# A change to a kernel

A Trainium2 kernel in Tile. Each change is traced through the code before it is run; then its result is given, and at the end why.

## The inputs

The reference program's inputs, by name, type and shape:

~~~text
x: float32 [2, 512, 256]
ctx_1024: float32 [2, 1024, 256]
mask_BxS2_if0: int32 [2, 1024]
g_xattn: float32 [4]
g_ffn: float32 [4]
L0_xattn_Wk: float32 [256, 256]
L0_xattn_bk: float32 [256]
L0_xattn_Wv: float32 [256, 256]
L0_xattn_bv: float32 [256]
L0_xattn_Wq: float32 [256, 256]
L0_xattn_bq: float32 [256]
L0_xattn_Woff: float32 [80, 256]
L0_xattn_boff: float32 [80]
L0_xattn_Wo: float32 [256, 256]
L0_xattn_bo: float32 [256]
L0_ffn_rhs: float32 [256, 256]
L1_xattn_Wq: float32 [16, 256, 8]
L1_xattn_Wk: float32 [16, 256, 8]
L1_xattn_Wv: float32 [16, 256, 8]
L1_xattn_Wo: float32 [128, 256]
L1_ffn_Wg: float32 [256, 8]
L1_ffn_bg: float32 [8]
L1_ffn_W1: float32 [8, 256, 1024]
L1_ffn_W2: float32 [8, 1024, 256]
L2_xattn_Wq: float32 [256, 256]
L2_xattn_bq: float32 [256]
L2_xattn_Wk: float32 [256, 256]
L2_xattn_bk: float32 [256]
L2_xattn_Wv: float32 [256, 256]
L2_xattn_bv: float32 [256]
L2_xattn_Wo: float32 [256, 256]
L2_xattn_bo: float32 [256]
L2_ffn_w1_w: float32 [1024, 256]
L2_ffn_w1_s: float32 [1024]
L2_ffn_w2_w: float32 [1024, 256]
L2_ffn_w2_s: float32 [1024]
L2_ffn_h1_w: float32 [1024, 1024]
L2_ffn_h1_s: float32 [1024]
L2_ffn_h2_w: float32 [1024, 1024]
L2_ffn_h2_s: float32 [1024]
L2_ffn_w3_w: float32 [256, 1024]
L2_ffn_w3_s: float32 [256]
L3_xattn_Wq: float32 [256, 32]
L3_xattn_bq: float32 [32]
L3_xattn_Wk: float32 [256, 32]
L3_xattn_bk: float32 [32]
L3_xattn_Wv: float32 [256, 32]
L3_xattn_bv: float32 [32]
L3_xattn_Wo: float32 [32, 256]
L3_xattn_bo: float32 [256]
L3_ffn_W_r: float32 [256, 256]
L3_ffn_W_k: float32 [256, 256]
L3_ffn_W_v: float32 [256, 256]
L3_ffn_mu_r: float32 [256]
L3_ffn_mu_k: float32 [256]
~~~

## The kernel

This version passes the check below. Parts that the changes do not touch are left out, as marked.

~~~python
from contextlib import ExitStack
import numpy as np
import concourse.bacc as bacc
import concourse.bass as bass
import concourse.tile as tile
from concourse import mybir
from concourse.bass import ts
from concourse.bass_utils import run_bass_kernel_spmd
from concourse.masks import make_identity
from concourse._compat import with_exitstack
F32 = mybir.dt.float32
I32 = mybir.dt.int32
BF16 = mybir.dt.bfloat16
AF = mybir.ActivationFunctionType
ALU = mybir.AluOpType
AX = mybir.AxisListType
P = 128
B, S, D = 2, 512, 256
M = 1024
T = B * S
NB = T // P
BPB = S // P
DC = D // P
NH0, NK, HD0 = 16, 5, 16
NSMP = NH0 * NK
# ... lines 26 to 31 stand in the diff
    "g": 8, "bq0": 256, "boff": 80, "bo0": 256, "bg": 8,
    "bv2": 512, "bo2": 256, "w3s": 256, "bv3": 256, "bo3": 256,
}
COLS = {
    "bk0": 2, "bv0": 2, "bq0": 2, "heads": 64, "bk1": 4, "bq2": 4, "bk2": 4, "w1s": 8, "w2s": 8, "h1s": 8, "h2s": 8,
    "bq3": 2, "bk3": 2, "mur": 2, "muk": 2,
}
def _offsets(sizes):
    at, out = 0, {}
    for name, n in sizes.items():
        out[name] = slice(at, at + n)
        at += n
    return out, at
ROW_AT, NROW = _offsets(ROWS)
COL_AT, NCOL = _offsets(COLS)
def ts_(i, n):
    return slice(i * n, (i + 1) * n)
def _bc(ap, shape):
    return ap.broadcast_to(shape)
class _Net:
    def __init__(self, ctx: ExitStack, tc: tile.TileContext, d, out):
        self.tc, self.nc, self.d, self.out = tc, tc.nc, d, out
        pool = lambda name, bufs, **k: ctx.enter_context(tc.tile_pool(name=name, bufs=bufs, **k))
        self.const = pool("const", 1)
        self.ctx = ctx
        self.hp = pool("hp", 1)
        self.wk = pool("wk", 2)
        self.sm = pool("sm", 3)
        self.pss = pool("pss", 2, space=bass.MemoryType.PSUM)
        self.ps1 = pool("ps1", 4, space=bass.MemoryType.PSUM)
        self.dram = pool("dram", 1, space=bass.MemoryType.DRAM)
        self.flip = 0
    def after_layer_0(self):
        self.big = self.ctx.enter_context(self.tc.tile_pool(name="big", bufs=1))
    def wide(self, name):
        return lambda shape: self.big.tile(shape, F32, tag="wide", name=name, bufs=4)
    def copy(self, out, in_):
        self.flip ^= 1
        if self.flip:
            self.nc.scalar.copy(out, in_)
        else:
            self.nc.vector.tensor_copy(out, in_)
    def row(self, name):
        return self.rows[:, ROW_AT[name]]
# ... lines 76 to 81 left out
    def setup(self):
        nc, d = self.nc, self.d
        self.x = self.const.tile([P, NB, D], F32, name="x")
        xv = d["x"].rearrange("(n p) f -> p n f", p=P)
        self.ctxT = self.const.tile([P, DC, B, M + 1], F32, name="ctxT")
        for dc in range(DC):
            nc.sync.dma_start(
                self.ctxT[:, dc, :, :M], d["ctxT"][ts(dc, P)].rearrange("p (b m) -> p b m", b=B)
            )
        self.rows = self.const.tile([P, NROW], F32, name="rows")
        nc.scalar.dma_start(self.rows, d["rows"].partition_broadcast(P))
        self.cols = self.const.tile([P, NCOL], F32, name="cols")
        nc.scalar.dma_start(self.cols, d["cols"])
        for b in range(B):
            nc.scalar.dma_start(self.x[:, ts(b, BPB)], xv[:, ts(b, BPB)])
        nc.vector.memset(self.ctxT[:, :, :, M : M + 1], 0.0)
        self.ident = self.const.tile([P, P], F32, name="ident")
        make_identity(nc, self.ident)
        self.identb = self.const.tile([P, P], BF16, name="identb")
        nc.vector.tensor_copy(self.identb, self.ident)
        self.ones = self.const.tile([P, P], F32, name="ones")
        nc.vector.memset(self.ones, 1.0)
        self.tg = self.const.tile([P, 8], F32, name="tg")
        nc.scalar.activation(self.tg, self.row("g"), AF.Tanh)
    def statistics(self):
        nc = self.nc
        st = self.sm.tile([P, NB, 6], F32, tag="st", name="st")
        mv = self.sm.tile([P, NB, 2], F32, tag="mv", name="mv")
        for n in range(NB):
            nc.vector.bn_stats(st[:, n, :], self.x[:, n, :])
            nc.vector.bn_aggr(mv[:, n, :], st[:, n, :])
        rs = self.sm.tile([P, NB], F32, tag="rs", name="rs")
        nc.vector.tensor_scalar(rs, mv[:, :, 1], LN_EPS, None, ALU.add)
        nc.scalar.activation(rs, rs, AF.Sqrt)
        nc.vector.reciprocal(rs, rs)
        return mv[:, :, 0], rs
    def normalized(self, n, stats):
        mean, rs = stats
        h = self.wk.tile([P, D], F32, tag="h", name="h", bufs=2)
        self.nc.vector.tensor_scalar(
            h, self.x[:, n, :], mean[:, n : n + 1], rs[:, n : n + 1], ALU.subtract, ALU.mult
        )
        return h
    def norm_transposed(self):
        stats = self.statistics()
        hT = self.hp.tile([P, DC, T], F32, tag="hT", name="hT")
        for n2 in range(NB // 2):
            tp = self.ps1.tile([P, DC, 2, P], F32, tag="one", name="tp")
            for k in range(2):
                h = self.normalized(2 * n2 + k, stats)
                for dc in range(DC):
                    self.nc.tensor.transpose(tp[:, dc, k, :], h[:, ts(dc, P)], self.ident)
            self.copy(hT[:, :, ts(n2, 2 * P)], tp.rearrange("p c k t -> p c (k t)"))
        return hT
    def residual(self, n, ps, gate, bias=None):
        nc = self.nc
        if bias is not None:
            t = self.wk.tile([P, D], F32, tag="res", name="res")
            nc.vector.tensor_tensor(t, ps, self.row(bias), ALU.add)
            ps = t
        nc.vector.scalar_tensor_tensor(
            self.x[:, n, :], ps, self.tg[:, gate : gate + 1], self.x[:, n, :], ALU.mult, ALU.add
        )
    def project_out(self, n, o, width, w, gate, bank, bias=None):
# ... lines 146 to 148 left out
        tp = bank(DC * P).rearrange("p (c t) -> p c t", c=DC)
        for c in range(ncc):
            nc.tensor.transpose(tp[:cp, c, :], o[:, c * cp : (c + 1) * cp], self.ident)
        oT = self.wk.tile([P, DC, P], F32, tag="oT", name="oT")
        self.copy(oT[:cp, :ncc, :], tp[:cp, :ncc, :])
        ps = bank(D)
# ... lines 155 to 159 left out
    def sampled_attention(self):
        nc, tc = self.nc, self.tc
        with ExitStack() as ctx:
            lp = ctx.enter_context(tc.tile_pool(name="l0", bufs=1))
# ... lines 164 to 168 left out
            hT = self.norm_transposed()
            with tc.tile_pool(name="l0w", bufs=1) as wp:
                self.window_attention(wp, hT, wq, m, bad)
            flag = nc.values_load(bad[0:1, 0:1], min_val=0, max_val=1)
# ... lines 173 to 175 left out
                ps = self.ps1.tile([P, D], F32, tag="one", name="pso0")
# ... lines 177 to 182 left out
    def window_attention(self, lp, hT, wq, m, bad):
        nc, tc = self.nc, self.tc
        W = 8
        wk = self.weight("wkT0", D, D, lp, "wk")
        wv = self.weight("wvT0", D, D, lp, "wv")
# ... lines 188 to 193 left out
        edge = self.ps1.tile([P, 2, DC, B, 7], F32, tag="one", name="edge")
        for i, (to, w, bias) in enumerate(((KW, wk, "bk0"), (VW, wv, "bv0"))):
            for c in range(DC):
                for b in range(B):
                    ps = self.ps1.tile([P, S], F32, tag="one", name="pkv")
# ... lines 199 to 221 left out
            ps = self.pss.tile([P, T], F32, tag="sc", name="pqT")
# ... lines 223 to 232 left out
        for b in range(B):
            ps = [self.ps1.tile([P, S], F32, tag="one", name=f"ps0{w4}") for w4 in range(2)]
            for c in range(DC):
                for w4 in range(2):
                    pr = [lp.tile([P, 2, S], F32, tag="pr", bufs=5, name="pr") for _ in range(2)]
# ... lines 238 to 250 left out
        with tc.tile_pool(name="loc", bufs=1) as tp:
# ... lines 252 to 254 left out
        by_token = [
            self.pss.tile([P, BPB, 2, 4, 32], F32, tag="sc", name="s0") for _ in range(B)
# ... lines 257 to 266 left out
        for b in range(B):
            self.window_weights(lp, b, by_token[b], hat, A)
            tp = self.ps1.tile([P, BPB, P], F32, tag="one", name="tpA")
# ... lines 270 to 274 left out
        for b in range(B):
            for c in range(DC):
                acc = self.ps1.tile([P, S], F32, tag="one", name="acc")
                for t in range(4):
                    odd, r0 = t // 2, 2 * (t % 2)
                    pw = self.pss.tile([P, 2, S], F32, tag="sc", name="pw0")
# ... lines 281 to 286 left out
                    pv = lp.tile([P, 2, S], F32, tag="pr", bufs=5, name="pv0")
# ... lines 288 to 299 left out
    def outside(self, lp, m, pos, bad):
        nc = self.nc
        NS = NB * NSMP
# ... lines 303 to 318 left out
        ps = self.ps1.tile([P, 1], F32, tag="one", name="pcnt")
        nc.tensor.matmul(ps, lhsT=self.ones, rhs=cnt, start=True, stop=True)
        nc.vector.tensor_scalar(bad, ps, float(P * NS), None, ALU.is_lt)
    def hats(self, lp, m, pos):
        nc = self.nc
        NS = NB * NSMP
# ... lines 325 to 327 left out
        nc.scalar.activation(hat, hat, AF.Relu, bias=self.ones[:, 0:1], scale=-1.0)
# ... lines 329 to 336 left out
    def window_weights(self, lp, b, s, hat, A):
        nc = self.nc
        N5 = BPB * NSMP
        sh = [P, BPB, NH0, NK]
        dims = lambda x: x.rearrange("p (n h k) -> p n h k", h=NH0, k=NK)
        new = lambda name, n: lp.tile([P, n], F32, tag=name, name=name, bufs=2)
        h = [dims(hat[:, j, b * N5 : (b + 1) * N5]) for j in range(4)]
        sc, t = new("sc0", N5), new("sc1", N5)
        sw = s.rearrange("p n a w h -> p n (a w) h")
        for j in range(4):
            to = sc if j == 0 else t
# ... lines 348 to 353 left out
        mx = new("mx0", N5 // NK)
        flat = [P, N5 // NK, NK]
        nc.vector.tensor_reduce(mx, by_head(sc), AX.X, ALU.max)
        nc.vector.tensor_tensor(by_head(sc), by_head(sc), _bc(mx.unsqueeze(2), flat), ALU.subtract)
        nc.scalar.activation(sc, sc, AF.Exp, scale=0.5 * HD0**-0.5)
# ... lines 359 to 369 left out
    def gathered_attention(self, hT, wq, m):
        nc, tc = self.nc, self.tc
        with ExitStack() as ctx:
            lp = ctx.enter_context(tc.tile_pool(name="l0g", bufs=1))
# ... lines 374 to 378 left out
            for b in range(B):
                for j in range(M // P):
                    ps = self.pss.tile([P, 2, 512], F32, tag="sc", name="pkv")
# ... lines 382 to 390 left out
                    kv = lp.tile([P, NH0, 2, 32], F32, tag="kv", bufs=2, name="kv")
# ... lines 392 to 404 left out
                ps = self.ps1.tile([P, D], F32, tag="one", name="pq")
# ... lines 406 to 412 left out
            HB = NH0 // 2
            HS = HB * NK
            for n in range(NB):
                o = lp.tile([P, D], F32, tag="o", name="o0", bufs=2)
                for hb in range(2):
                    g = lp.tile([P, HS, 64], F32, tag="g", name="g", bufs=2)
                    c0 = n * NSMP + hb * HS
                    for c in range(HS):
                        nc.gpsimd.indirect_dma_start(
                            out=g[:, c, :],
                            out_offset=None,
                            in_=table[:, :],
                            in_offset=bass.IndirectOffsetOnAxis(
# ... lines 426 to 432 left out
                tp = self.ps1.tile([P, DC, P], F32, tag="one", name="tpg")
# ... lines 434 to 436 left out
    def locations(self, lp, tp, qT, woff, m):
        nc, d = self.nc, self.d
        NS = NB * NSMP
# ... lines 440 to 445 left out
        pm = self.ps1.tile([P, B], F32, tag="one", name="pm")
# ... lines 447 to 455 left out
        nc.gpsimd.iota(
            ii, pattern=[[0, B], [P, BPB], [0, NH0], [1, NK]], base=-(NK + 1) // 2,
            channel_multiplier=1,
# ... lines 459 to 463 left out
            ps = self.ps1.tile([P, NSMP], F32, tag="one", name="poff")
# ... lines 465 to 489 left out
        for b in range(B):
            sl = ts(b, NS // B)
            q = tp.tile([P, NS // B], F32, tag="lq", bufs=2, name="q2")
# ... lines 493 to 496 left out
        nc.vector.tensor_scalar(m, m, float(M) / float(M - 1), -0.5, ALU.mult, ALU.add)
        return pos
    def neighbours(self, tp, m):
        nc = self.nc
        NS = NB * NSMP
        row = tp.tile([P, NS], F32, name="row")
        nc.vector.tensor_scalar(row, m, -0.5, MAGIC, ALU.add, ALU.add)
        nc.vector.tensor_scalar(row, row, MAGIC, 0.0, ALU.subtract, ALU.max)
        nc.vector.tensor_scalar(row, row, float(M - 2), None, ALU.min)
        nc.vector.tensor_tensor(m, m, row, ALU.subtract)
        wa = tp.tile([P, NS], F32, name="wa")
        wb = tp.tile([P, NS], F32, name="wb")
        for w, at in ((wa, 0.0), (wb, -1.0)):
# ... lines 510 to 513 left out
        bi = tp.tile([P, NS], I32, tag="lt", bufs=2, name="bi")
        nc.gpsimd.iota(
            bi, pattern=[[M * NH0, B], [0, BPB], [1, NH0], [0, NK]], base=0, channel_multiplier=0
        )
        bf = tp.tile([P, NS], F32, tag="lt", bufs=2, name="bf")
        nc.vector.tensor_copy(bf, bi)
        idx = tp.tile([P, NS], I32, name="idx")
        nc.vector.scalar_tensor_tensor(idx, row, float(NH0), bf, ALU.mult, ALU.add)
        return wa, wb, idx
    def sampled_block(self, l2, g, wa, wb, q, o, HB, HS):
        nc = self.nc
        kv = l2.tile([P, HS, 32], F32, tag="kvi", name="kvi")
        kw = l2.tile([P, HS, 32], F32, tag="kwi", name="kwi")
        sh = [P, HS, 32]
        nc.vector.tensor_tensor(kv, g[:, :, 0:32], _bc(wa.unsqueeze(2), sh), ALU.mult)
        nc.vector.tensor_tensor(kw, g[:, :, 32:64], _bc(wb.unsqueeze(2), sh), ALU.mult)
        nc.vector.tensor_tensor(kv, kv, kw, ALU.add)
        pr = l2.tile([P, HB, NK, HD0], F32, tag="pr", name="pr")
        nc.vector.tensor_tensor(
            pr,
            kv[:, :, 0:HD0].rearrange("p (h k) f -> p h k f", k=NK),
            _bc(q.rearrange("p (h f) -> p h f", f=HD0).unsqueeze(2), [P, HB, NK, HD0]),
            ALU.mult,
        )
        sc = self.sm.tile([P, HB, NK], F32, tag="sc0", name="sc0")
        nc.vector.tensor_reduce(sc, pr, AX.X, ALU.add)
        mx = self.sm.tile([P, HB], F32, tag="mx0", name="mx0")
        nc.vector.tensor_reduce(mx, sc, AX.X, ALU.max)
        nc.vector.tensor_tensor(sc, sc, _bc(mx.unsqueeze(2), [P, HB, NK]), ALU.subtract)
        nc.scalar.activation(sc, sc, AF.Exp, scale=HD0**-0.5)
        nc.vector.tensor_reduce(mx, sc, AX.X, ALU.add)
        nc.vector.reciprocal(mx, mx)
        nc.vector.tensor_tensor(sc, sc, _bc(mx.unsqueeze(2), [P, HB, NK]), ALU.mult)
        nc.vector.tensor_tensor(
            pr.rearrange("p h k f -> p (h k) f"),
            kv[:, :, HD0:32],
            _bc(sc.rearrange("p h k -> p (h k)").unsqueeze(2), [P, HS, HD0]),
            ALU.mult,
        )
        nc.vector.tensor_reduce(
            o.rearrange("p (h f) -> p h f", f=HD0),
            pr.rearrange("p h k f -> p h f k"),
            AX.X,
            ALU.add,
        )
    def int8_ffn(self, gate):
        nc = self.nc
        with ExitStack():
            lp = lambda shape, dt, name: self.big.tile(shape, dt, tag="e", name=name, bufs=4)
            rT = self.weight("rhsT", D, D, self.big, "q")
            am = self.sm.tile([P, DC], F32, tag="am", name="am")
            nc.vector.tensor_reduce(am, rT, AX.X, ALU.max, apply_absolute_value=True)
            nc.vector.tensor_scalar(am, am, 1e-12, None, ALU.max)
            ra = self.sm.tile([P, DC], F32, tag="ra", name="ra")
            nc.vector.tensor_scalar(ra, am, 1.0 / 127.0, None, ALU.mult)
            rr = self.sm.tile([P, DC], F32, tag="rr", name="rr")
# ... lines 570 to 573 left out
            tp = self.ps1.tile([P, DC, D], BF16, tag="one", name="tpr")
            for c in range(DC):
                for k in range(DC):
                    nc.tensor.transpose(tp[:, k, ts(c, P)], rq[:, c, ts(k, P)], self.identb)
            rw = lp([P, DC, D], BF16, "rw")
            nc.vector.tensor_copy(rw, tp)
            dg = lp([P, DC, P], F32, "dg")
            ps = self.ps1.tile([P, D], F32, tag="one", name="prs")
            for c in range(DC):
                nc.vector.tensor_scalar(dg[:, c, :], self.ident, ra[:, c : c + 1], None, ALU.mult)
                nc.tensor.matmul(
                    ps[:, ts(c, P)], lhsT=self.ones, rhs=dg[:, c, :], start=True, stop=True
                )
            rsb = lp([P, D], F32, "rsb")
            nc.vector.tensor_copy(rsb, ps)
            stats = self.statistics()
            for n in range(NB):
                h = self.normalized(n, stats)
                la = self.sm.tile([P, 1], F32, tag="la", name="la")
                nc.vector.tensor_reduce(la, h, AX.X, ALU.max, apply_absolute_value=True)
                nc.vector.tensor_scalar(la, la, 1e-12, 1.0 / 127.0, ALU.max, ALU.mult)
                lr = self.sm.tile([P, 1], F32, tag="lr", name="lr")
                nc.vector.reciprocal(lr, la)
                hq = self.wk.tile([P, D], BF16, tag="hq", name="hq")
                self.quantize(hq, h, lr)
# ... lines 599 to 605 stand in the diff
                    nc.tensor.matmul(
                        ps, lhsT=hqT[:, c, :], rhs=rw[:, c, :], start=(c == 0), stop=(c == DC - 1)
                    )
                t = self.wk.tile([P, D], F32, tag="res", name="ti8")
                nc.vector.scalar_tensor_tensor(
                    t, ps, la, rsb, ALU.mult, ALU.mult
                )
                self.residual(n, t, gate)
    def quantize(self, out, in_, inv):
        nc = self.nc
        t = self.wk.tile([P, D], F32, tag="qt", name="qt")
        nc.vector.tensor_scalar(t, in_, inv, MAGIC, ALU.mult, ALU.add)
        nc.vector.tensor_scalar(out, t, MAGIC, None, ALU.subtract)
    def keys_values(self, name, H, HD, bv=None):
        nc = self.nc
        G = H // 4
# ... lines 622 to 627 stand in the diff
                ps = self.pss.tile([P, M], F32, tag="sc", name="pk")
                for dc in range(DC):
                    for t in range(2):
                        nc.tensor.matmul(
                            ps[:, ts(t, 512)], lhsT=wk[:, dc, ts(c, P)],
                            rhs=self.ctxT[:, dc, b, ts(t, 512)],
                            start=(dc == 0), stop=(dc == DC - 1),
                        )
# ... lines 636 to 659 stand in the diff
        HV = H * HD
        G = H // 4
        rows = min(HV, P)
        nch = HV // rows
        wq = self.weight(f"{name}_wq", D, G * P, self.wk, "wproj")
        wo = self.wk.tile([P, DC, D], F32, tag="wo", name="wo", bufs=1)
        nc.sync.dma_start(
            wo[:rows, :nch, :], self.d[f"{name}_wo"].rearrange("(c p) n -> p c n", c=nch)
        )
        hT = self.norm_transposed()
        QT = self.big.tile([P, G, T], F32, tag="q", name="QT")
        for c in range(G):
            ps = self.pss.tile([P, T], F32, tag="sc", name="pQ")
            for dc in range(DC):
                for t in range(2):
                    nc.tensor.matmul(
                        ps[:, ts(t, 512)], lhsT=wq[:, dc, ts(c, P)], rhs=hT[:, dc, ts(t, 512)],
                        start=(dc == 0), stop=(dc == DC - 1),
                    )
            if bq is not None:
# ... lines 680 to 682 left out
            else:
                self.copy(QT[:, c, :], ps)
        nms = [
            self.sm.tile([P, BPB, 4, 32], F32, tag=f"nms{k}", name=f"nms{k}", bufs=1)
# ... lines 687 to 690 left out
        groups = [(b, g) for b in range(B) for g in range(G)]
        N = len(groups)
        NU = 4 * BPB
# ... lines 694 to 696 left out
        banks = [self.ps1.tile([P, S], F32, tag="one", name=f"bank{k}") for k in range(4)]
# ... lines 698 to 700 left out
        def largest(u):
# ... lines 702 to 704 left out
            if s == 0:
                part[n] = self.sm.tile([P, BPB, 2, 4], F32, tag="part", name="part", bufs=2)
            sc = self.pss.tile([P, 2, 512], F32, tag="sc", name="scores")
            for i in range(2):
                r = 32 * (2 * pair + i)
                nc.tensor.matmul(
                    sc[:, i, :], lhsT=QT[r : r + 32, g, (b * BPB + k) * P : (b * BPB + k + 1) * P],
                    rhs=KT[g][r : r + 32, b, ts(half, 512)], start=True, stop=True,
                )
            nc.vector.tensor_reduce(
                part[n][:, k, half, 2 * pair : 2 * pair + 2], sc, AX.X, ALU.max, negate=True
            )
        def augment(n):
            b, g = groups[n]
            nm = nms[n % 2]
            nc.vector.tensor_tensor(
                nm[:, :, :, HD], part[n][:, :, 0, :], part[n][:, :, 1, :], ALU.min
            )
            tp = bank(S)
            for k in range(BPB):
                nc.tensor.transpose(
                    tp[:, ts(k, P)], nm[:, k].rearrange("p h f -> p (h f)"), self.ident
                )
            qa = self.wk.tile([P, S], F32, tag="qa", name="qa")
            nc.vector.tensor_tensor(qa, tp, QT[:, g, ts(b, S)], ALU.add)
            augmented[n] = qa
# ... lines 731 to 739 left out
        def values(n, j, e):
            b, g = groups[n]
            po = bank(S)
            for h in range(4):
                nc.tensor.matmul(
                    po[32 * h : 32 * h + 32, :], lhsT=V[b][:, j, ts(4 * g + h, 32)],
                    rhs=e[:, h, :], start=True, stop=True,
                )
            if j == 0:
                part["oT"] = self.big.tile([P, S], F32, tag="avT", name="avT", bufs=2)
                nc.scalar.copy(part["oT"], po)
            else:
                t = self.big.tile([P, S], F32, tag="avj", name="avj", bufs=2)
                nc.scalar.copy(t, po)
                nc.gpsimd.tensor_tensor(part["oT"], part["oT"], t, ALU.add)
        def divided(n):
            b, g = groups[n]
            oT = part["oT"]
            if g == 0:
                out[b] = self.wk.tile([P, BPB, HV], F32, tag="o4", name="o4", bufs=1)
            tp = bank(BPB * P).rearrange("p (k h f) -> p k h f", k=BPB, h=4)
            for k in range(BPB):
                nc.tensor.transpose(
                    tp[:, k].rearrange("p h f -> p (h f)"), oT[:, ts(k, P)], self.ident
                )
            rc = self.sm.tile([P, BPB, 4], F32, tag="rc", name="rc", bufs=2)
            nc.vector.reciprocal(rc, tp[:, :, :, HD])
            nc.vector.tensor_tensor(
                out[b][:, :, 4 * HD * g : 4 * HD * (g + 1)].rearrange(
                    "p k (h f) -> p k h f", f=HD
                ),
                tp[:, :, :, :HD],
                _bc(rc.unsqueeze(3), [P, BPB, 4, HD]),
                ALU.mult,
            )
        def finished(b, k):
            self.project_out(b * BPB + k, out[b][:, k, :], HV, wo, gate, bank, bo)
# ... lines 777 to 783 left out
        def up_to(u):
            nonlocal ahead
            while ahead < min(u, N * NU):
                largest(ahead)
                ahead += 1
                if ahead % NU == 0:
                    later.append([2, augment, ahead // NU - 1])
                yield
        for _ in up_to(LEAD):
            run_later()
        for n in range(N):
            for s in range(NU):
                run_later()
                for _ in up_to(n * NU + s + 1 + LEAD):
                    pass
                j = s // 2
                if s % 2 == 0:
                    e = self.big.tile([P, 4, S], F32, tag="e", name="e", bufs=4)
                for h in (2, 3) if s % 2 == 0 else (0, 1):
                    exponentials(n, j, h, e)
                if s % 2 == 1:
                    later.append([LAG, values, n, j, e])
                    if s == NU - 1:
                        later.append([LAG + 2, divided, n])
                        b, g = groups[n]
                        if g == G - 1:
                            for k in range(BPB):
# ... lines 811 to 817 stand in the diff
            w1 = self.wide("w1e")([P, DC, HID])
            nc.sync.dma_start(w1, d["W1"][e].rearrange("(c p) n -> p c n", p=P))
            w2 = self.wide("w2e")([P, HC, D])
# ... lines 821 to 827 stand in the diff
                nc.tensor.matmul(
                    ps[:, n, :], lhsT=hT[:, dc, ts(n, P)], rhs=wg[:, dc, :],
# ... lines 830 to 836 stand in the diff
        nc.vector.tensor_tensor(p, p, _bc(r.unsqueeze(2), sh), ALU.subtract)
        nc.scalar.activation(p, p, AF.Exp)
# ... lines 839 to 891 stand in the diff
        w2 = self.weight("w2T", D, HID, self.big, "wide", bufs=4)
        hT = self.norm_transposed()
        def pairs(name):
            t = [
                self.big.tile([P, 2, T], F32, tag="e", name=f"{name}{k}", bufs=4)
                for k in range(HC // 2)
            ]
            return lambda c, at: t[c // 2][:, c % 2, at]
        def halves(name):
            t = [self.big.tile([P, HC, 512], F32, tag=f"v{k}", name=f"{name}{k}") for k in range(2)]
            return lambda c, at: t[at.start // 512][:, c, at.start % 512 : at.start % 512 + at.stop - at.start]
        h1 = pairs("hid1")
        for oc in range(HC):
            pa = self.pss.tile([P, T], F32, tag="sc", name="pa")
            pb = self.pss.tile([P, T], F32, tag="sc", name="pb")
            for ps, w in ((pa, w1), (pb, w2)):
                for dc in range(DC):
                    for t in range(2):
                        nc.tensor.matmul(
                            ps[:, ts(t, 512)], lhsT=w[:, dc, ts(oc, P)], rhs=hT[:, dc, ts(t, 512)],
                            start=(dc == 0), stop=(dc == DC - 1),
                        )
            si = self.wk.tile([P, T], F32, tag="e", name="si")
            nc.scalar.activation(si, pa, AF.Silu, scale=self.col("w1s")[:, oc : oc + 1])
            for t in range(2):
                nc.vector.scalar_tensor_tensor(
                    h1(oc, ts_(t, 512)), pb[:, ts(t, 512)], self.col("w2s")[:, oc : oc + 1],
# ... lines 919 to 921 left out
        self.gelu_layer("h1T", "h1s", h1, h2)
        h3 = pairs("hid3")
        self.gelu_layer("h2T", "h2s", h2, h3)
        w3 = self.weight("w3T", HID, D, self.big, "wide", bufs=4)
        for n in range(NB):
            ps = self.ps1.tile([P, D], F32, tag="one", name="pw3")
            for c in range(HC):
                nc.tensor.matmul(
                    ps, lhsT=h3(c, ts_(n, P)), rhs=w3[:, c, :], start=(c == 0), stop=(c == HC - 1)
                )
            t = self.wk.tile([P, D], F32, tag="res", name="tw3")
            nc.vector.tensor_tensor(t, ps, self.row("w3s"), ALU.mult)
            self.residual(n, t, gate)
    def gelu_layer(self, name, scale, src, dst):
        nc = self.nc
        OW = 2 * P
        for og in range(HID // OW):
            w = self.wide("wg_h")([P, HC, OW])
# ... lines 940 to 942 left out
            for k in range(2):
                oc = 2 * og + k
                ps = self.pss.tile([P, T], F32, tag="sc", name="pg")
                for c in range(HC):
                    for t in range(2):
                        nc.tensor.matmul(
                            ps[:, ts(t, 512)], lhsT=w[:, c, ts(k, P)], rhs=src(c, ts_(t, 512)),
                            start=(c == 0), stop=(c == HC - 1),
# ... lines 951 to 956 left out
    def channel_mix_ffn(self, gate, done):
        nc = self.nc
        wr = self.weight("wrT", D, D, self.big, "wide", bufs=4)
        wkk = self.weight("wkT", D, D, self.big, "wide", bufs=4)
        wv = self.weight("wvT", D, D, self.big, "wide", bufs=4)
        om = self.sm.tile([P, 2 * DC], F32, tag="om", name="om", bufs=1)
        nc.vector.tensor_scalar(om[:, :DC], self.col("mur"), -1.0, 1.0, ALU.mult, ALU.add)
        nc.vector.tensor_scalar(om[:, DC:], self.col("muk"), -1.0, 1.0, ALU.mult, ALU.add)
        hT = self.norm_transposed()
        mixed = []
        for i, (mu, tag) in enumerate((("mur", "v0"), ("muk", "v1"))):
            m = self.big.tile([P, DC, B, S], F32, tag=tag, name=f"mix_{mu}")
            for dc in range(DC):
                h = hT[:, dc, :].rearrange("p (b s) -> p b s", b=B)
# ... lines 971 to 978 left out
            mixed.append(m.rearrange("p c b s -> p c (b s)"))
        xr, xk = mixed
        kT = self.big.tile([P, DC, T], F32, tag="q", name="kact")
        for ec in range(DC):
            ps = self.pss.tile([P, T], F32, tag="sc", name="pkm")
# ... lines 984 to 988 left out
                    )
            rl = self.wk.tile([P, T], F32, tag="e", name="rl")
            nc.scalar.activation(rl, ps, AF.Relu)
            nc.vector.tensor_tensor(kT[:, ec, :], rl, rl, ALU.mult)
        for n in range(NB):
            pr = self.ps1.tile([P, D], F32, tag="one", name="pr3")
            pv = self.ps1.tile([P, D], F32, tag="one", name="pv3")
            for ps, a, w in ((pr, xr, wr), (pv, kT, wv)):
                for dc in range(DC):
                    nc.tensor.matmul(
                        ps, lhsT=a[:, dc, ts(n, P)], rhs=w[:, dc, :],
                        start=(dc == 0), stop=(dc == DC - 1),
                    )
            sg = self.wk.tile([P, D], F32, tag="res", name="sg")
            nc.scalar.activation(sg, pr, AF.Sigmoid)
            nc.vector.tensor_tensor(sg, sg, pv, ALU.mult)
            self.residual(n, sg, gate)
            done(n)
# ... lines 1007 to 1019 stand in the diff
        scale = float(np.float32(1.0) / np.sqrt(np.float32(32.0)))
        self.attention("l3", *kv, 8, 4, scale, 3, "bq3", "bo3")
        self.channel_mix_ffn(
            7, lambda n: self.nc.sync.dma_start(ov[:, n, :], self.x[:, n, :])
        )
@with_exitstack
def flamingo_kernel(ctx: ExitStack, tc: tile.TileContext, d, out):
    _Net(ctx, tc, d, out).run()
def _by_32(w, heads, behind=0.0):
    hd = w.shape[-1] // heads
    out = np.zeros((*w.shape[:-1], heads, 32), w.dtype)
    out[..., :hd] = w.reshape(*w.shape[:-1], heads, hd)
    out[..., hd] = behind
    return out.reshape(*w.shape[:-1], heads * 32)
def _layout(i):
    i = {k: np.asarray(v) for k, v in i.items()}
    by_head = lambda w: w.transpose(1, 0, 2).reshape(D, -1)
    pair = lambda k, v: np.stack(
        [k.reshape(*k.shape[:-1], 16, 16), v.reshape(*v.shape[:-1], 16, 16)], axis=-2
    ).reshape(*k.shape[:-1], 512)
    d = {
        "x": i["x"].reshape(T, D),
        "ctxT": i["ctx_1024"].transpose(2, 0, 1).reshape(D, B * M),
        "mask": i["mask_BxS2_if0"],
        "wkvT0": pair(i["L0_xattn_Wk"].T, i["L0_xattn_Wv"].T),
        "wkT0": i["L0_xattn_Wk"].T,
        "wvT0": i["L0_xattn_Wv"].T,
        "wqT0": i["L0_xattn_Wq"].T,
        "woffT0": i["L0_xattn_Woff"].T,
        "woT0": i["L0_xattn_Wo"].T,
        "rhsT": i["L0_ffn_rhs"].T,
# ... lines 1051 to 1054 left out
        "wg": i["L1_ffn_Wg"],
        "W1": i["L1_ffn_W1"],
        "W2": i["L1_ffn_W2"],
        "w1T": i["L2_ffn_w1_w"].T,
        "w2T": i["L2_ffn_w2_w"].T,
        "h1T": i["L2_ffn_h1_w"].T,
        "h2T": i["L2_ffn_h2_w"].T,
        "w3T": i["L2_ffn_w3_w"].T,
        "wrT": i["L3_ffn_W_r"].T,
        "wkT": i["L3_ffn_W_k"].T,
        "wvT": i["L3_ffn_W_v"].T,
    }
    for name, heads in (("l2", 16), ("l3", 8)):
# ... lines 1068 to 1072 left out
    rows = {
# ... lines 1074 to 1076 left out
        "bv2": _by_32(i["L2_xattn_bv"], 16, 1.0), "bo2": i["L2_xattn_bo"],
        "w3s": i["L2_ffn_w3_s"], "bv3": _by_32(i["L3_xattn_bv"], 8, 1.0), "bo3": i["L3_xattn_bo"],
    }
    d["rows"] = np.concatenate([rows[k] for k in ROWS])
# ... lines 1081 to 1089 left out
    cols = {k: v.reshape(-1, P).T for k, v in cols.items()}
    p = np.arange(P)
    head = 8 * np.arange(DC)[:, None] + p // HD0
    cols["heads"] = (head.T[:, :, None] == np.arange(32)).astype(np.float32).reshape(P, -1)
    own = (p % NH0)[:, None, None, None] == head[None, None]
    odd = (p // NH0 % 2)[:, None, None, None] == np.arange(2)[None, :, None, None]
    d["spread"] = (own & odd).astype(np.float32).reshape(P, -1)
    d["bkv"] = pair(i["L0_xattn_bk"], i["L0_xattn_bv"])
    d["cols"] = np.concatenate([cols[k] for k in COLS], axis=1)
    return {k: np.ascontiguousarray(v) for k, v in d.items()}
def kernel(**inputs):
# ... lines 1101 to 1103 left out
    d = {
        k: nc.dram_tensor(
            f"in_{k}", v.shape, mybir.dt.from_np(v.dtype), kind="ExternalInput"
# ... lines 1107 to 1109 left out
    out = nc.dram_tensor("out", (T, D), F32, kind="ExternalOutput").ap()
# ... lines 1111 to 1113 left out
    return r.results[0]["out"].reshape(B, S, D)
~~~

## The check

Each version is built for the chip and then run in the instruction-level simulator with its race detector on. The run must end, and the outputs must be finite and agree with the reference within bounds. A version can fail by a data race, a semaphore race, a deadlock, NaN or inf, wrong values, a read of memory that it has not written, or a refusal by the build. The simulator fills memory that was never written with NaN and refuses most reads of bytes that still belong to an earlier tile. Tile gives a tile its slot at its first write; tiles of one tag take their slots in the order in which the code first writes them, while other ready work may be reordered; a deadlock over slots is found when the kernel is built. The race detector takes semaphore waits and drains, with what follows from them, as order. Queue order serves between TensorE's matmuls and transposes, except in the row-tile case below; on another engine it does not order a compute instruction's write after an earlier compute instruction's read, whatever the distance. It also counts as data races, when nothing orders them, two engines on one PSUM bank and 32-partition quadrant, reads included; two matmuls from different row tiles of one tiling mode into one bank and quadrant; and two Pool instructions in which different Q7 cores both read or both write the same 16 partitions, the cores being counted from each operand's start partition. A wait on an engine's compute instruction covers its earlier compute instructions. Most reads of SBUF or PSUM bytes last written under another tensor's name are refused, padding included.

## Change 1, to the kernel above

~~~diff
--- before.py
+++ after.py
@@ -26,6 +26,8 @@
 HID = 1024
 HC = HID // P
 NE = 8
+CAP = 192
+HCAP = CAP // 2
 LN_EPS = 1e-5
 MAGIC = 12582912.0
 ROWS = {
@@ -599,7 +601,7 @@
                 tp = self.ps1.tile([P, DC, P], BF16, tag="one", name="tpq")
                 for c in range(DC):
                     nc.tensor.transpose(tp[:, c, :], hq[:, ts(c, P)], self.identb)
-                hqT = self.wk.tile([P, DC, P], BF16, tag="hqT", name="hqT")
+                hqT = self.wk.tile([P, DC, P], BF16, tag="oT", name="hqT")
                 self.copy(hqT, tp)
                 ps = self.ps1.tile([P, D], F32, tag="one", name="pi8")
                 for c in range(DC):
@@ -622,6 +624,24 @@
         bk = self.col(f"bk{name[1]}")
         wk = self.weight(f"{name}_wk", D, G * P, self.wk, "wproj")
         wv = self.weight(f"{name}_wv", D, H * 32, self.wk, "wproj")
+        V = []
+        for b in range(B):
+            v = self.big.tile([P, M // P, H * 32], F32, tag=f"v{b}", name=f"V{b}")
+            V.append(v)
+            for j in range(M // P):
+                ps = self.ps1.tile([P, H * 32], F32, tag="one", name="pv")
+                for dc in range(DC):
+                    nc.tensor.matmul(
+                        ps, lhsT=self.ctxT[:, dc, b, ts(j, P)], rhs=wv[:, dc, :],
+                        start=(dc == 0), stop=(dc == DC - 1),
+                    )
+                if bv is not None:
+                    nc.vector.tensor_tensor(v[:, j, :], ps, self.row(bv), ALU.add)
+                else:
+                    self.copy(v[:, j, :], ps)
+            if bv is None:
+                ones = v.rearrange("p j (h f) -> p j h f", f=32)[:, :, :, HD]
+                nc.gpsimd.memset(ones, 1.0)
         KT = [self.wide("KT")([P, B, M]) for _ in range(G)]
         for c in range(G):
             for b in range(B):
@@ -636,24 +656,6 @@
                 nc.scalar.activation(
                     KT[c][:, b, :], ps, AF.Identity, bias=bk[:, c : c + 1]
                 )
-        V = []
-        for b in range(B):
-            v = self.big.tile([P, M // P, H * 32], F32, tag=f"v{b}", name=f"V{b}")
-            V.append(v)
-            for j in range(M // P):
-                ps = self.ps1.tile([P, H * 32], F32, tag="one", name="pv")
-                for dc in range(DC):
-                    nc.tensor.matmul(
-                        ps, lhsT=self.ctxT[:, dc, b, ts(j, P)], rhs=wv[:, dc, :],
-                        start=(dc == 0), stop=(dc == DC - 1),
-                    )
-                if bv is not None:
-                    nc.vector.tensor_tensor(v[:, j, :], ps, self.row(bv), ALU.add)
-                else:
-                    self.copy(v[:, j, :], ps)
-            if bv is None:
-                ones = v.rearrange("p j (h f) -> p j h f", f=32)[:, :, :, HD]
-                nc.gpsimd.memset(ones, 1.0)
         return KT, V
     def attention(self, name, KT, V, H, HD, scale, gate, bq=None, bo=None):
         nc = self.nc
@@ -811,7 +813,7 @@
                                 later.append([LAG + 5 + 2 * k, finished, b, k])
         while later:
             run_later()
-    def moe_ffn(self, gate):
+    def moe_ffn(self, gate, meanwhile):
         nc, d = self.nc, self.d
         wg = self.weight("wg", D, NE, self.sm, "wg", bufs=1)
         def load(e):
@@ -821,7 +823,99 @@
             nc.sync.dma_start(w2, d["W2"][e].rearrange("(c p) n -> p c n", p=P))
             return w1, w2
         ws = load(0)
-        hT = self.norm_transposed()
+        stats = self.statistics()
+        rows = self.big.tile([P, NB, D], F32, tag="q", name="rows_h")
+        hT = self.hp.tile([P, DC, T], F32, tag="hT", name="hT")
+        for n2 in range(NB // 2):
+            tp = self.ps1.tile([P, DC, 2, P], F32, tag="one", name="tp")
+            for k in range(2):
+                n = 2 * n2 + k
+                nc.vector.tensor_scalar(
+                    rows[:, n, :], self.x[:, n, :], stats[0][:, n : n + 1], stats[1][:, n : n + 1],
+                    ALU.subtract, ALU.mult,
+                )
+                for dc in range(DC):
+                    nc.tensor.transpose(tp[:, dc, k, :], rows[:, n, ts(dc, P)], self.ident)
+            self.copy(hT[:, :, ts(n2, 2 * P)], tp.rearrange("p c k t -> p c (k t)"))
+        p, dest, some, many = self.gates(gate, hT, wg)
+        for n in range(NB):
+            nc.gpsimd.indirect_dma_start(
+                out=self.xg[:, :],
+                out_offset=bass.IndirectOffsetOnAxis(ap=dest[:, n : n + 1], axis=0),
+                in_=rows[:, n, :],
+                in_offset=None,
+            )
+        def arrive(e):
+            xe = self.big.tile([HCAP, 2, D], F32, tag="avT", name="xe", bufs=2)
+            nc.scalar.dma_start(
+                xe, self.xg[e * CAP : (e + 1) * CAP].rearrange("(t p) f -> p t f", p=HCAP)
+            )
+            tp = self.ps1.tile([P, DC, 2, HCAP], F32, tag="one", name="tpx")
+            for t in range(2):
+                for dc in range(DC):
+                    nc.tensor.transpose(
+                        tp[:, dc, t, :], xe[:, t, ts(dc, P)], self.ident[:HCAP, :HCAP]
+                    )
+            xeT = self.wk.tile([P, DC, CAP], F32, tag="qa", name="xeT")
+            self.copy(xeT, tp.rearrange("p c t s -> p c (t s)"))
+            return xeT
+        def hidden(xeT, w1):
+            h1 = self.big.tile([P, HC, CAP], F32, tag="e", name="h1", bufs=4)
+            for fp in range(HC // 4):
+                ps = self.pss.tile([P, 2, 2, 256], F32, tag="sc", name="ph1")
+                for k in range(4):
+                    for dc in range(DC):
+                        nc.tensor.matmul(
+                            ps[:, k // 2, k % 2, :CAP], lhsT=w1[:, dc, ts(4 * fp + k, P)],
+                            rhs=xeT[:, dc, :], start=(dc == 0), stop=(dc == DC - 1),
+                        )
+                for k2 in range(2):
+                    to, fr = h1[:, 4 * fp + 2 * k2 : 4 * fp + 2 * k2 + 2, :], ps[:, k2, :, :CAP]
+                    if k2:
+                        nc.vector.tensor_scalar(to, fr, 0.0, None, ALU.max)
+                    else:
+                        nc.scalar.activation(to, fr, AF.Relu)
+            return h1
+        def leave(e, h1, w2):
+            y = self.big.tile([HCAP, 2, D], F32, tag="avj", name="ye", bufs=2)
+            ps = self.ps1.tile([HCAP, 2, D], F32, tag="one", name="py")
+            for t in range(2):
+                for fc in range(HC):
+                    nc.tensor.matmul(
+                        ps[:, t, :], lhsT=h1[:, fc, ts(t, HCAP)], rhs=w2[:, fc, :],
+                        start=(fc == 0), stop=(fc == HC - 1),
+                    )
+            self.copy(y, ps)
+            nc.scalar.dma_start(
+                self.yg[e * CAP : (e + 1) * CAP].rearrange("(t p) f -> p t f", p=HCAP), y
+            )
+        before = None
+        for e in range(NE):
+            xeT = arrive(e)
+            h1 = hidden(xeT, ws[0])
+            if before is not None:
+                leave(*before)
+            before = (e, h1, ws[1])
+            if e + 1 < NE:
+                ws = load(e + 1)
+        leave(*before)
+        meanwhile()
+        for n in range(NB):
+            y = self.wk.tile([P, D], F32, tag="res", name="yn")
+            nc.gpsimd.indirect_dma_start(
+                out=y,
+                out_offset=None,
+                in_=self.yg[:, :],
+                in_offset=bass.IndirectOffsetOnAxis(ap=dest[:, n : n + 1], axis=0),
+            )
+            nc.vector.scalar_tensor_tensor(
+                self.x[:, n, :], y, some[:, n : n + 1], self.x[:, n, :], ALU.mult, ALU.add
+            )
+        flag = nc.values_load(many[0:1, 0:1], min_val=0, max_val=1)
+        with self.tc.If(flag != 0):
+            self.all_experts(hT, p)
+    def gates(self, gate, hT, wg):
+        nc = self.nc
         ps = self.ps1.tile([P, NB, NE], F32, tag="one", name="plg")
         for n in range(NB):
             for dc in range(DC):
@@ -830,7 +924,7 @@
                     start=(dc == 0), stop=(dc == DC - 1),
                 )
         sh = [P, NB, NE]
-        new = lambda k, shape: self.sm.tile(shape, F32, tag=f"gt{k}", name=f"gt{k}", bufs=1)
+        new = lambda k, shape, dt=F32: self.sm.tile(shape, dt, tag=f"gt{k}", name=f"gt{k}", bufs=1)
         p, r, q = new(0, sh), new(1, [P, NB]), new(2, sh)
         nc.vector.tensor_tensor(p, ps, _bc(self.row("bg").unsqueeze(1), sh), ALU.add)
         nc.vector.tensor_reduce(r, p, AX.X, ALU.max)
@@ -839,53 +933,105 @@
         nc.vector.tensor_reduce(r, p, AX.X, ALU.add)
         nc.vector.reciprocal(r, r)
         nc.vector.tensor_tensor(p, p, _bc(r.unsqueeze(2), sh), ALU.mult)
-        ri, rk = self.sm.tile([P, NE], I32, tag="ri", name="ri", bufs=1), new(3, [P, NE])
-        nc.gpsimd.iota(ri, pattern=[[-1, NE]], base=NE, channel_multiplier=0)
-        nc.vector.tensor_copy(rk, ri)
+        rk = self.rank
         nc.vector.tensor_reduce(r, p, AX.X, ALU.max)
         nc.vector.tensor_tensor(q, p, _bc(r.unsqueeze(2), sh), ALU.is_equal)
         nc.vector.tensor_tensor(q, q, _bc(rk.unsqueeze(1), sh), ALU.mult)
         nc.vector.tensor_reduce(r, q, AX.X, ALU.max)
         nc.vector.tensor_tensor(q, q, _bc(r.unsqueeze(2), sh), ALU.is_equal)
         nc.vector.tensor_tensor(p, p, q, ALU.mult)
-        pd = self.ps1.tile([P, NB, NE], F32, tag="one", name="pd")
-        nc.tensor.matmul(
-            pd.rearrange("p n e -> p (n e)"), lhsT=self.ones, rhs=p.rearrange("p n e -> p (n e)"),
-            start=True, stop=True,
-        )
-        dn = new(4, [P, NE])
-        nc.vector.tensor_reduce(dn, pd.rearrange("p n e -> p e n"), AX.X, ALU.add)
+        qc = new(5, [P, NB + 1, NE])
+        nc.gpsimd.memset(qc[:, 0, :], 0.0)
+        for n in range(NB):
+            nc.vector.tensor_tensor(qc[:, n + 1, :], qc[:, n, :], q[:, n, :], ALU.add)
+        flat = lambda t: t.rearrange("p n e -> p (n e)")
+        pr = self.ps1.tile([P, NB, NE], F32, tag="one", name="prk")
+        nc.tensor.matmul(flat(pr), lhsT=self.upper, rhs=flat(q), start=True, stop=False)
+        nc.tensor.matmul(flat(pr), lhsT=self.ones, rhs=flat(qc[:, :NB, :]), start=False, stop=True)
+        pd = self.ps1.tile([P, NB + 1, NE], F32, tag="one", name="pd")
+        nc.tensor.matmul(flat(pd[:, :NB, :]), lhsT=self.ones, rhs=flat(p), start=True, stop=True)
+        nc.tensor.matmul(pd[:, NB, :], lhsT=self.ones, rhs=qc[:, NB, :], start=True, stop=True)
+        t, own, home = new(6, sh), new(7, [P, NB]), new(8, [P, NB])
+        nc.vector.tensor_tensor(t, q, pr, ALU.mult)
+        nc.vector.tensor_reduce(own, t, AX.X, ALU.add)
+        nc.vector.tensor_tensor(t, q, _bc(self.first.unsqueeze(1), sh), ALU.mult)
+        nc.vector.tensor_reduce(home, t, AX.X, ALU.add)
+        nc.vector.tensor_tensor(home, home, own, ALU.add)
+        nc.vector.tensor_scalar(own, own, float(CAP), None, ALU.is_ge)
+        t2, dest = new(9, [P, NB]), new(10, [P, NB], I32)
+        nc.vector.tensor_tensor(t2, self.behind, home, ALU.subtract)
+        nc.vector.tensor_tensor(t2, t2, own, ALU.mult)
+        nc.vector.tensor_tensor(dest, home, t2, ALU.add)
+        dn, some, mx = new(4, [P, NE]), new(11, [P, NB]), new(12, [P, 1])
+        few, many = new(13, [P, 1]), new(14, [P, 1], I32)
+        nc.vector.tensor_reduce(mx, pd[:, NB, :], AX.X, ALU.max)
+        nc.vector.tensor_scalar(few, mx, float(CAP), None, ALU.is_le)
+        nc.vector.tensor_scalar(many, mx, float(CAP), None, ALU.is_gt)
+        nc.vector.tensor_reduce(dn, pd[:, :NB, :].rearrange("p n e -> p e n"), AX.X, ALU.add)
         nc.vector.tensor_scalar(dn, dn, 1e-6, None, ALU.add)
         nc.vector.reciprocal(dn, dn)
         nc.vector.tensor_tensor(p, p, _bc(dn.unsqueeze(1), sh), ALU.mult)
         nc.vector.tensor_scalar(p, p, float(T), self.tg[:, gate : gate + 1], ALU.mult, ALU.mult)
+        nc.vector.tensor_reduce(some, p, AX.X, ALU.add)
+        nc.vector.tensor_scalar(some, some, few, None, ALU.mult)
+        return p, dest, some, many
+    def prepare_routing(self):
+        nc = self.nc
+        self.xg = self.dram.tile([NE * CAP + T, D], F32, name="xg")
+        self.yg = self.dram.tile([NE * CAP + T, D], F32, name="yg")
+        zero = self.wk.tile([P, D], F32, tag="h", name="zero", bufs=2)
+        nc.gpsimd.memset(zero, 0.0)
+        for to, k in ((self.xg[: NE * CAP], NE * CAP // P), (self.yg[NE * CAP :], T // P)):
+            nc.scalar.dma_start(
+                to.rearrange("(k p) f -> p k f", p=P), _bc(zero.unsqueeze(1), [P, k, D])
+            )
+        self.rank, self.first, self.behind = (
+            self.const.tile([P, n], F32, name=name)
+            for n, name in ((NE, "rank"), (NE, "first"), (NB, "behind"))
+        )
+        for to, n, step, base, by in (
+            (self.rank, NE, -1, NE, 0), (self.first, NE, CAP, 0, 0), (self.behind, NB, P, NE * CAP, 1)
+        ):
+            i = self.sm.tile([P, 8], I32, tag="ri", name="ri", bufs=1)
+            nc.gpsimd.iota(i, pattern=[[step, n]], base=base, channel_multiplier=by)
+            nc.vector.tensor_copy(to, i)
+        self.upper = self.const.tile([P, P], F32, name="upper")
+        nc.gpsimd.memset(self.upper, 1.0)
+        nc.gpsimd.affine_select(
+            out=self.upper, in_=self.upper, pattern=[[1, P]], compare_op=ALU.is_gt, fill=0.0,
+            base=0, channel_multiplier=-1,
+        )
+    def all_experts(self, hT, p):
+        nc, d = self.nc, self.d
         for e in range(NE):
-            w1, w2 = ws
-            if e + 1 < NE:
-                ws = load(e + 1)
-            h1 = [
-                self.big.tile([P, HC, 512], F32, tag=tag, name=f"h1{tag}") for tag in ("v0", "v1")
-            ]
-            for fc in range(HC):
-                ps = self.pss.tile([P, T], F32, tag="sc", name="ph1")
-                for dc in range(DC):
-                    for t in range(2):
+            w1 = self.wide("w1a")([P, DC, HID])
+            nc.sync.dma_start(w1, d["W1"][e].rearrange("(c p) n -> p c n", p=P))
+            w2 = self.wide("w2a")([P, HC, D])
+            nc.sync.dma_start(w2, d["W2"][e].rearrange("(c p) n -> p c n", p=P))
+            for t in range(2):
+                h1 = [
+                    self.big.tile([P, HC // 2, 512], F32, tag="e", name=f"h1{k}", bufs=4)
+                    for k in range(2)
+                ]
+                for fc in range(HC):
+                    ps = self.ps1.tile([P, 512], F32, tag="one", name="ph1")
+                    for dc in range(DC):
                         nc.tensor.matmul(
-                            ps[:, ts(t, 512)], lhsT=w1[:, dc, ts(fc, P)], rhs=hT[:, dc, ts(t, 512)],
+                            ps, lhsT=w1[:, dc, ts(fc, P)], rhs=hT[:, dc, ts(t, 512)],
                             start=(dc == 0), stop=(dc == DC - 1),
                         )
-                nc.scalar.activation(h1[0][:, fc, :], ps[:, 0:512], AF.Relu)
-                nc.vector.tensor_scalar(h1[1][:, fc, :], ps[:, 512:1024], 0.0, None, ALU.max)
-            for n in range(NB):
-                ps = self.ps1.tile([P, D], F32, tag="one", name="py")
-                for fc in range(HC):
-                    nc.tensor.matmul(
-                        ps, lhsT=h1[n // BPB][:, fc, ts(n % BPB, P)], rhs=w2[:, fc, :],
-                        start=(fc == 0), stop=(fc == HC - 1),
-                    )
-                nc.vector.scalar_tensor_tensor(
-                    self.x[:, n, :], ps, p[:, n, e : e + 1], self.x[:, n, :], ALU.mult, ALU.add
-                )
+                    nc.scalar.activation(h1[fc // 4][:, fc % 4, :], ps, AF.Relu)
+                for n in range(t * BPB, (t + 1) * BPB):
+                    ps = self.ps1.tile([P, D], F32, tag="one", name="py")
+                    for fc in range(HC):
+                        nc.tensor.matmul(
+                            ps, lhsT=h1[fc // 4][:, fc % 4, ts(n % BPB, P)], rhs=w2[:, fc, :],
+                            start=(fc == 0), stop=(fc == HC - 1),
+                        )
+                    nc.vector.scalar_tensor_tensor(
+                        self.x[:, n, :], ps, p[:, n, e : e + 1], self.x[:, n, :],
+                        ALU.mult, ALU.add,
+                    )
     def ternary_ffn(self, gate):
         nc = self.nc
         w1 = self.weight("w1T", D, HID, self.big, "wide", bufs=4)
@@ -1007,13 +1153,14 @@
     def run(self):
         ov = self.out.rearrange("(n p) f -> p n f", p=P)
         self.setup()
+        self.prepare_routing()
         self.sampled_attention()
         self.after_layer_0()
         kv = self.keys_values("l1", 16, 8)
         self.int8_ffn(4)
         self.attention("l1", *kv, 16, 8, D**-0.5, 1)
-        self.moe_ffn(5)
-        kv = self.keys_values("l2", 16, 16, "bv2")
+        kv = []
+        self.moe_ffn(5, lambda: kv.extend(self.keys_values("l2", 16, 16, "bv2")))
         self.attention("l2", *kv, 16, 16, 0.25, 2, "bq2", "bo2")
         self.ternary_ffn(6)
         kv = self.keys_values("l3", 8, 4, "bv3")
~~~

### Trace

1. The diff, hunk by hunk.
- Constants: `CAP = 192`, `HCAP = 96`.
- `int8_ffn`: `hqT` moves from tag "hqT" to "oT" in pool `wk`.
- `keys_values`: the V block (tags "v0"/"v1", PSUM tag "one") moves ahead of the KT block (tag "wide", PSUM tag "sc").
- `moe_ffn`: takes `meanwhile`; `rows` (tag "q"), scatter to `self.xg`, per-expert `xe` ("avT"), `xeT` ("qa"), `h1` ("e"), `ye` ("avj"), DMA to `self.yg`, then `meanwhile()`, gather, and an `If` with `all_experts`.
- `gates`: ranks within experts, `dest`, `some`, `many`; new tiles gt5 to gt14 in `sm`.
- `prepare_routing`: DRAM tiles, zero fill, `rank`, `first`, `behind`, `upper`.
- `all_experts`: dense fallback, with `w1a`/`w2a` (tag "wide") and `h1` (tag "e").
- `run`: calls `prepare_routing`; the l2 `keys_values` is now called as `meanwhile`, inside `moe_ffn`.

2. `hqT`, tag "oT". BF16 [P, 2, 128] is 512 B; `oT` is F32 [P, 2, 128], 1024 B. The slot takes the larger. Each trip writes all of `hqT` by `self.copy(hqT, tp)` before the matmuls read it. The tile is temporary, so nothing outlives its trip. Closed.

3. V before KT. Does V need anything KT wrote? It reads `self.ctxT`, `wv` and a row bias, none from KT. `wk` and `wv` are both loaded earlier, as before. For l1 the column `HD` = 8 is set to 1.0 by the Pool memset after the copies, with the same relative order as before. Closed.

4. DRAM coverage. `xg` and `yg` have 8·192 + 1024 = 2560 rows. The fill zeroes `xg[:1536]` (k = 12) and `yg[1536:]` (k = 8). `arrive(e)` reads `xg[192e : 192e+192]`, last 1344 to 1535: all zeroed first. `leave` writes `yg[0:1536]` over e = 0..7. The gather takes row `dest`, either home below 1536 or `behind` = 1536 + 128n + p, at most 2559. Every such row is written. The scatter names `self.xg[:, :]`, so the tracker sees it between the fill and the reads. Closed.

5. Routing values. `upper` keeps 1 where column − partition > 0, so `lhsT=self.upper` counts earlier tokens within a block. `qc[:, n]` sums q over blocks before n; n = 0 reads the memset zeros. The ones-matmul adds those totals over partitions with `start=False`, into the bank the first matmul just cleared and set. An example: expert 3, rank 5, gives home 576 + 5 = 581. Rank 192 gives own = 1 after `is_ge`, so dest = home + (behind − home) = behind. With a maximum count at or below 192, few = 1 and many = 0; otherwise some = 0 and the fallback adds everything. Every selected token takes one row of its own, home by expert and rank or its own `behind`, so scatter indices are unique. Closed.

6. PSUM in the expert path. `ph1` is [P, 2, 2, 256] F32, 4096 B, two banks; each half-bank group finishes its two matmuls before the next `start`. The Trainium skill's PSUM page says `first_mm` clears bits, not data, so the finished half stays. In `pd`, the second `start=True` follows a completed group in other columns. `tpx` is 2·2·96·4 = 1536 B, `py` 2048 B: one bank each. Closed.

7. Slots in the expert loop. Tag "wide" has `bufs=4`. load(0) takes two, after `hidden(0)` load(1) takes two, load(2) comes after `leave(0)` in the code of trip 1, by which load(0)'s pair has had its last reader. `h1` in "e" has at most two live of four, 6144 B against e's 8192 B. `xe` and `ye` are 2048 B, equal to `avT` and `avj`. `rows` is 8192 B within QT's 16384 B. Closed for the loop.

8. `meanwhile()`. It runs `keys_values("l2", 16, 16, "bv2")`. G = 16 // 4 = 4. `KT = [self.wide("KT")([P, B, M]) for _ in range(G)]` makes four tiles of tag "wide", each 2·1024·4 = 8192 B. Its V tiles take "v0" and "v1", whose last users are those of l1's attention. The first KT writes wait for load(6)/load(7) weights, freed by `hidden` and `leave` for experts 6 and 7, which come earlier. So the four KT tiles do get slots. After that, all four "wide" slots hold KT.

9. Is any KT freed before `all_experts`? They are read in `largest`, `rhs=KT[g][r : r + 32, b, ts(half, 512)]`, called from `attention("l2", *kv, ...)`, which `run` invokes after `moe_ffn` returns. A release depends on all accessors, so all four slots are held until the l2 attention has scored its groups.

10. Inside the `If`: `w1 = self.wide("w1a")([P, DC, HID])`, written at once by `nc.sync.dma_start(w1, ...)`. `wide` uses tag "wide" with `bufs=4`, the same pool and slots. That write is the fifth live tile of the tag. It comes after the KT writes in code, and tiles of one tag are first written in code order, so `w1a` cannot slip ahead of KT.

11. Can attention run ahead of the `If`, freeing KT? The l2 attention starts with `hT = self.norm_transposed()`, which reads `self.x`. `all_experts` writes `self.x[:, n, :]` in its `scalar_tensor_tensor`, so the statistics and `QT` must come after it. The scores that read KT need QT. Hence: `w1a` waits for a KT slot, KT's release waits for the scores, the scores wait for x, and x waits for the `If` body that begins with `w1a`. The cycle is closed.

12. Does a false flag avoid it? The body is traced and given slots at build whatever `many` is at run time, so even balanced routing does not save it. The "e" tag is free there, and `h1` was moved off "v0"/"v1", where V is live; only "wide" collides.

13. Remaining places. Space: the new const tiles are little over 512 B; the total cannot be formed from the printed lines. `iota` and `affine_select` work in SBUF; `dest` is I32 written by VectorE, as `idx` is in the passing code's form, with whole numbers below 2^24. VectorE operations with a PSUM input (`pr`, `pd`) have only one each. Nothing here is met before the slots.

14. Weighing. The slot cycle is certain on every schedule, for it follows from tag counts and the data path through `self.x`. Everything else traced is sound. The forecast is a deadlock over "wide" slots, found at build.

Verdict before the run: it deadlocks (chance of passing: 4 in 100).

### Result

The version deadlocked.

~~~text
DeadlockException: Deadlock detected!
Tile nms0_9991 (needed by I-9993, InstMemset from kernel.py::692) is waiting for a slot of tag 'nms0' (without tag= or offset=, a tile's tag is its name) of pool 'sm' (bufs=1); all of that tag's slots are held by nms0_7478.
Tile nms1_9992 (needed by I-9994, InstMemset from kernel.py::692) is waiting for a slot of tag 'nms1' (without tag= or offset=, a tile's tag is its name) of pool 'sm' (bufs=1); all of that tag's slots are held by nms1_7479.
Tile wo_9913 (needed by I-9914, InstDMACopy from kernel.py::668) is waiting for a slot of tag 'wo' (without tag= or offset=, a tile's tag is its name) of pool 'wk' (bufs=1); all of that tag's slots are held by wo_7388.
Tile w1a_6170 (needed by I-6169, BassTileConditionalBlock from kernel.py::915) is waiting for a slot of tag 'wide' of pool 'big' (bufs=4); all of that tag's slots are held by KT_6063, KT_6064, KT_6065, KT_6066.
Tile w_l3_wv_9817 (needed by I-9818, InstDMACopy from kernel.py::82) is waiting for a slot of tag 'wproj' of pool 'wk' (bufs=2); all of that tag's slots are held by w_l2_wq_7386, w_l3_wk_9815.
If the tiles on a line above must be live at the same time, raise bufs= for their tag or give some of them another tag.
  line 1258, in kernel: with tile.TileContext(nc) as tc:
~~~

## Trying a fix

Steps 8 to 11 found it: w1a_6170, needed by the conditional block, waits while KT_6063 to KT_6066 hold "wide"; the message's nms, wo and wproj waits lie downstream. The fallback's w1a and w2a need slots free before l2 attention; "e", with four of 8192 bytes, has them.

~~~diff
--- before.py
+++ after.py
@@ -1005,7 +1005,7 @@
         nc, d = self.nc, self.d
         for e in range(NE):
-            w1 = self.wide("w1a")([P, DC, HID])
+            w1 = self.big.tile([P, DC, HID], F32, tag="e", name="w1a", bufs=4)
             nc.sync.dma_start(w1, d["W1"][e].rearrange("(c p) n -> p c n", p=P))
-            w2 = self.wide("w2a")([P, HC, D])
+            w2 = self.big.tile([P, HC, D], F32, tag="e", name="w2a", bufs=4)
             nc.sync.dma_start(w2, d["W2"][e].rearrange("(c p) n -> p c n", p=P))
             for t in range(2):
~~~

The block no longer asks for "wide", so it can run before l2 attention frees KT. In "e" the two weights and two h1 tiles fill exactly four slots of 8192 bytes; the second half's h1 tiles wait only for the first half's matmuls. Earlier h1 tiles are released by leave, and attention's come later. No space is added. The remaining risk is a fault in routing or DMA code that the failed build never let run. Chance of passing: 76 in 100.

The patched version passed the check.

The patched version passed, so the build now finds slots and the check found no second fault; whether its inputs make the flag true, so that the fallback's body runs, is not shown. It was not run on a chip. The patch cures the fault. It gives up room for prefetch in the fallback: two weights and two `h1` tiles fill "e", so the next expert's loads wait for one of those tiles to be released, where four free slots of "wide" would hold two pairs.

## Why change 1 failed

The deciding rule is the slot count of a tag: a tile waits until its tag has a free slot, and a slot is freed only after all the tile's accessors. It comes from Tile's way of giving slots, and the message confirms it.

Before the change `moe_ffn` also loaded through tag "wide", but `keys_values("l2", ...)` ran after it, so no l2 `KT` was live.

On a chip. The build stops while the instructions are being ordered, so no program exists and nothing reaches a chip.

The trace in hindsight. The forecast of the trace was right. Steps 8 to 11 decided it.

Step 11 is false in "The l2 attention starts with `hT = self.norm_transposed()`": the `wq` weight and the `wo` load come first, and the message shows `w_l2_wq_7386` and `wo_7388` already holding slots. Neither reads `KT`, so the cycle stands.

The result settles step 12: the message names the conditional block itself as the one lacking a slot, so the fallback needs slots whatever `many` would be. Step 13 left the space total open because lines are left out; the patched version, which adds no space, passed. The trace named no second fault, and the run of the patched version showed none.

To carry over. When a change moves tile-producing work ahead of other code, count the slots of each tag that the work holds until after that code, and check that the code's own tiles of that tag still fit. For a conditional block this holds even if the branch is never taken.
